# Cross-attention phase: new places for the query transpose, its evacuation and one head group's probability transpose in the TensorE and ScalarE orders

A Trainium2 kernel in raw Bass, reviewed for correctness before it was run.

## The reference

~~~python
import numpy as np
import jax
import jax.numpy as jnp
def _softmax(x, axis=-1):
    return jax.nn.softmax(x, axis=axis)
def _gelu(x):
    return jax.nn.gelu(x, approximate=True)
def _silu(x):
    return jax.nn.silu(x)
def _sigmoid(x):
    return jax.nn.sigmoid(x)
def _layernorm(x, axis=-1, eps=1e-05):
    m = jnp.mean(x, axis=axis, keepdims=True)
    v = jnp.var(x, axis=axis, keepdims=True)
    return (x - m) / jnp.sqrt(v + eps)
def _scatter_add(tgt, idx, src, axis=0):
    return tgt.at[idx].add(src)
def _segment_sum(src, seg, n):
    return jax.ops.segment_sum(src, seg, n)
kernel_name = 'mk_perceiver_d1_seqx_r2_a02c39'
def setup_inputs(seed: int=0):
    np.random.seed(seed)
    _w = jnp.asarray
    def _rec_inputs():
        import jax
        import jax.numpy as jnp
        _rk = jax.random.key(seed)
        x = -0.0003929 + 0.9999 * jax.random.normal(jax.random.fold_in(_rk, 1), (32, 32, 512), jnp.float32)
        _lenS = 32 - jax.random.randint(jax.random.fold_in(_rk, 7), (32,), 0, max(1, 32 // 4) + 1, jnp.int32)
        _lenS2 = 257 - jax.random.randint(jax.random.fold_in(_rk, 8), (32,), 0, max(1, 257 // 4) + 1, jnp.int32)
        _ctx_1024P = jax.random.normal(jax.random.fold_in(_rk, 11), (32, 16, 512), jnp.float32)
        _ctx_1024c = jax.random.dirichlet(jax.random.fold_in(_rk, 511), 0.3 * jnp.ones((16,), jnp.float32), (32, 257))
        _ctx_1024t = jnp.einsum('bsk,bkd->bsd', _ctx_1024c, _ctx_1024P)
        _ctx_1024t = _ctx_1024t * jax.lax.rsqrt(jnp.mean(jnp.square(_ctx_1024t)) + 1e-12) * 0.953939
        ctx_1024 = -1.39393e-06 + 0.999914 * (_ctx_1024t + 0.3 * jax.random.normal(jax.random.fold_in(_rk, 611), (32, 257, 512), jnp.float32))
        _validS = jnp.arange(32)[None, :] < _lenS[:, None]
        _validS2 = jnp.arange(257)[None, :] < _lenS2[:, None]
        _causal = jnp.tril(jnp.ones((32, 32), dtype=bool))
        mask_BxS2_bf1 = jnp.ones((32, 257), dtype=bool)
        return (x, ctx_1024, mask_BxS2_bf1)
    x, ctx_1024, mask_BxS2_bf1 = _rec_inputs()
    def _L0_xattn_setup():
        import jax, jax.numpy as jnp
        import numpy as np
        GAMMA = 10.0
        BASE = 10000.0
        SCALE = 64 ** (-0.5)
        NUM_HEADS = 16
        def _larope(t, seq_len):
            B, H, L, D = t.shape
            inv_freq = 1.0 / BASE ** (jnp.arange(0, D, 2, dtype=jnp.float32) / D)
            pos = GAMMA * (jnp.arange(L, dtype=jnp.float32) / float(seq_len))
            ang = pos[:, None] * inv_freq
            cos = jnp.cos(ang)
            sin = jnp.sin(ang)
            te, to = (t[..., 0::2], t[..., 1::2])
            re = te * cos - to * sin
            ro = te * sin + to * cos
            return jnp.stack([re, ro], axis=-1).reshape(t.shape)
        key = jax.random.key(seed)
        ks = jax.random.split(key, 8)
        B, Lq, Lk, D = (8, 1024, 256, 512)
        s = D ** (-0.5)
        return {'x': jax.random.normal(ks[0], (B, Lq, D), jnp.float32), 'context': jax.random.normal(ks[1], (B, Lk, D), jnp.float32), 'context_mask': jnp.ones((B, Lk), dtype=bool), 'Wq': jax.random.normal(ks[2], (D, D), jnp.float32) * s, 'bq': jnp.zeros((D,), jnp.float32), 'Wkv': jax.random.normal(ks[3], (D, 2 * D), jnp.float32) * s, 'bkv': jnp.zeros((2 * D,), jnp.float32), 'Wo': jax.random.normal(ks[4], (D, D), jnp.float32) * s, 'bo': jnp.zeros((D,), jnp.float32)}
    _L0_xattn_all = _L0_xattn_setup()
    _L0_xattn_in = {k: v for k, v in _L0_xattn_all.items() if k in ('Wq', 'bq', 'Wkv', 'bkv', 'Wo', 'bo')}
    del _L0_xattn_all
    def _L0_attn_setup():
        import jax, jax.numpy as jnp
        import numpy as np
        B, S, D, H = (2, 1024, 512, 16)
        HD = D // H
        key = jax.random.key(seed)
        k1, k2, k3 = jax.random.split(key, 3)
        x = jax.random.normal(k1, (B, S, D), dtype=jnp.float32)
        c_attn_kernel = 0.02 * jax.random.normal(k2, (3 * D, D), dtype=jnp.float32)
        c_attn_bias = jnp.zeros((3 * D,), dtype=jnp.float32)
        c_proj_kernel = 0.02 * jax.random.normal(k3, (D, D), dtype=jnp.float32)
        c_proj_bias = jnp.zeros((D,), dtype=jnp.float32)
        return {'hidden_states': x, 'c_attn_kernel': c_attn_kernel, 'c_attn_bias': c_attn_bias, 'c_proj_kernel': c_proj_kernel, 'c_proj_bias': c_proj_bias}
    _L0_attn_all = _L0_attn_setup()
    _L0_attn_in = {k: v for k, v in _L0_attn_all.items() if k in ('c_attn_kernel', 'c_attn_bias', 'c_proj_kernel', 'c_proj_bias')}
    del _L0_attn_all
    def _L0_ffn_setup():
        import jax, jax.numpy as jnp
        import numpy as np
        B, S, D, O, E, K = (4, 1024, 512, 512, 8, 2)
        key = jax.random.key(seed)
        ks = jax.random.split(key, 5)
        scale_in = 1.0 / np.sqrt(D)
        x = jax.random.normal(ks[0], (B, S, D), dtype=jnp.float32)
        gate_w = jax.random.uniform(ks[1], (E, D), jnp.float32, -scale_in, scale_in)
        gate_b = jax.random.uniform(ks[2], (E,), jnp.float32, -scale_in, scale_in)
        expert_w = jax.random.uniform(ks[3], (E, D, O), jnp.float32, -scale_in, scale_in)
        expert_b = jax.random.uniform(ks[4], (E, O), jnp.float32, -scale_in, scale_in)
        return {'x': x, 'gate_w': gate_w, 'gate_b': gate_b, 'expert_w': expert_w, 'expert_b': expert_b}
    _L0_ffn_all = _L0_ffn_setup()
    _L0_ffn_in = {k: v for k, v in _L0_ffn_all.items() if k in ('gate_w', 'gate_b', 'expert_w', 'expert_b')}
    del _L0_ffn_all
    return {'x': x, 'ctx_1024': ctx_1024, 'mask_BxS2_bf1': mask_BxS2_bf1, 'L0_xattn_Wq': _L0_xattn_in['Wq'], 'L0_xattn_bq': _L0_xattn_in['bq'], 'L0_xattn_Wkv': _L0_xattn_in['Wkv'], 'L0_xattn_bkv': _L0_xattn_in['bkv'], 'L0_xattn_Wo': _L0_xattn_in['Wo'], 'L0_xattn_bo': _L0_xattn_in['bo'], 'L0_attn_c_attn_kernel': _L0_attn_in['c_attn_kernel'], 'L0_attn_c_attn_bias': _L0_attn_in['c_attn_bias'], 'L0_attn_c_proj_kernel': _L0_attn_in['c_proj_kernel'], 'L0_attn_c_proj_bias': _L0_attn_in['c_proj_bias'], 'L0_ffn_gate_w': _L0_ffn_in['gate_w'], 'L0_ffn_gate_b': _L0_ffn_in['gate_b'], 'L0_ffn_expert_w': _L0_ffn_in['expert_w'], 'L0_ffn_expert_b': _L0_ffn_in['expert_b']}
def reference(x, ctx_1024, mask_BxS2_bf1, L0_xattn_Wq, L0_xattn_bq, L0_xattn_Wkv, L0_xattn_bkv, L0_xattn_Wo, L0_xattn_bo, L0_attn_c_attn_kernel, L0_attn_c_attn_bias, L0_attn_c_proj_kernel, L0_attn_c_proj_bias, L0_ffn_gate_w, L0_ffn_gate_b, L0_ffn_expert_w, L0_ffn_expert_b):
    import jax
    import jax.numpy as jnp
    def _L0_xattn_ref(x, context, context_mask, Wq, bq, Wkv, bkv, Wo, bo):
        import jax, jax.numpy as jnp
        import numpy as np
        GAMMA = 10.0
        BASE = 10000.0
        SCALE = 64 ** (-0.5)
        NUM_HEADS = 16
        def _larope(t, seq_len):
            B, H, L, D = t.shape
            inv_freq = 1.0 / BASE ** (jnp.arange(0, D, 2, dtype=jnp.float32) / D)
            pos = GAMMA * (jnp.arange(L, dtype=jnp.float32) / float(seq_len))
            ang = pos[:, None] * inv_freq
            cos = jnp.cos(ang)
            sin = jnp.sin(ang)
            te, to = (t[..., 0::2], t[..., 1::2])
            re = te * cos - to * sin
            ro = te * sin + to * cos
            return jnp.stack([re, ro], axis=-1).reshape(t.shape)
        B, Lq, D = x.shape
        Lk = context.shape[1]
        H = NUM_HEADS
        hd = D // H
        q = x @ Wq + bq
        kv = context @ Wkv + bkv
        k, v = jnp.split(kv, 2, axis=-1)
        q = q.reshape(B, Lq, H, hd).transpose(0, 2, 1, 3)
        k = k.reshape(B, Lk, H, hd).transpose(0, 2, 1, 3)
        v = v.reshape(B, Lk, H, hd).transpose(0, 2, 1, 3)
        q = _larope(q, Lq)
        k = _larope(k, Lk)
        scores = jnp.einsum('bhqd,bhkd->bhqk', q, k) * SCALE
        scores = jnp.where(context_mask[:, None, None, :], scores, -jnp.inf)
        attn = jax.nn.softmax(scores, axis=-1)
        out = jnp.einsum('bhqk,bhkd->bhqd', attn, v)
        out = out.transpose(0, 2, 1, 3).reshape(B, Lq, H * hd)
        return out @ Wo + bo
    def _L0_attn_ref(hidden_states, c_attn_kernel, c_attn_bias, c_proj_kernel, c_proj_bias):
        import jax, jax.numpy as jnp
        import numpy as np
        B, S, D, H = (2, 1024, 512, 16)
        HD = D // H
        b, s, d = hidden_states.shape
        qkv = hidden_states @ c_attn_kernel.T + c_attn_bias
        q, k, v = jnp.split(qkv, 3, axis=2)
        q = q.reshape(b, s, H, HD)
        k = k.reshape(b, s, H, HD)
        v = v.reshape(b, s, H, HD)
        causal = jnp.tril(jnp.ones((s, s), dtype=bool))
        neg = jnp.finfo(jnp.float32).min
        bias = jnp.where(causal, 0.0, neg).astype(jnp.float32)
        scale = 1.0 / jnp.sqrt(jnp.float32(HD))
        scores = jnp.einsum('bqhd,bkhd->bhqk', q * scale, k) + bias
        attn_weights = jax.nn.softmax(scores, axis=-1)
        attn_output = jnp.einsum('bhqk,bkhd->bqhd', attn_weights, v)
        attn_output = attn_output.reshape(b, s, d)
        out = attn_output @ c_proj_kernel.T + c_proj_bias
        return out
    def _L0_ffn_ref(x, gate_w, gate_b, expert_w, expert_b):
        import jax, jax.numpy as jnp
        import numpy as np
        B, S, D, O, E, K = (4, 1024, 512, 512, 8, 2)
        logits = jnp.einsum('bsd,ed->bse', x, gate_w) + gate_b
        if K < E:
            topv, topi = jax.lax.top_k(logits, K)
            keep = jax.nn.one_hot(topi, E, dtype=jnp.float32).sum(axis=-2)
            logits = jnp.where(keep > 0, logits, -jnp.inf)
        gate_score = jax.nn.softmax(logits, axis=-1)
        expert_out = jnp.einsum('bsd,edo->bseo', x, expert_w) + expert_b
        out = jnp.einsum('bseo,bse->bso', expert_out, gate_score)
        return out
    x = x + _L0_xattn_ref(_layernorm(x, axis=-1), ctx_1024, mask_BxS2_bf1, L0_xattn_Wq, L0_xattn_bq, L0_xattn_Wkv, L0_xattn_bkv, L0_xattn_Wo, L0_xattn_bo)
    x = x + _L0_attn_ref(_layernorm(x, axis=-1), L0_attn_c_attn_kernel, L0_attn_c_attn_bias, L0_attn_c_proj_kernel, L0_attn_c_proj_bias)
    x = x + _L0_ffn_ref(_layernorm(x, axis=-1), L0_ffn_gate_w, L0_ffn_gate_b, L0_ffn_expert_w, L0_ffn_expert_b)
    return x
_drawn_inputs = setup_inputs
def setup_inputs(seed=0):
    import zlib
    import numpy as np
    out = dict(_drawn_inputs(seed))
    spreads = {'L0_xattn_bq': (0.0, 0.1),
     'L0_xattn_bkv': (0.0, 0.1),
     'L0_xattn_bo': (0.0, 0.1),
     'L0_attn_c_attn_bias': (0.0, 0.1),
     'L0_attn_c_proj_bias': (0.0, 0.1)}
    factors = {'L0_ffn_expert_b': 3.738}
    for name, (base, spread) in spreads.items():
        noise = np.random.default_rng([zlib.crc32(name.encode()), seed]).standard_normal(out[name].shape)
        drawn = base * np.exp(spread * noise) if base else spread * noise
        out[name] = jnp.asarray(drawn.astype(out[name].dtype))
    for name, factor in factors.items():
        out[name] = (out[name] * factor).astype(out[name].dtype)
    return out
~~~

## The kernel before

This version passed the check below.

Parts that the change does not touch are left out, as marked.

~~~python
from contextlib import ExitStack
import numpy as np
import concourse.bass as bass
from concourse import mybir
F32 = mybir.dt.float32
F32R = mybir.dt.float32r
U8 = mybir.dt.uint8
U32 = mybir.dt.uint32
I32 = mybir.dt.int32
ALU = mybir.AluOpType
ACT = mybir.ActivationFunctionType
AX = mybir.AxisListType
P = 128
B, S, D, LK = 32, 32, 512, 257
H, HD = 16, 32
KC = D // P
G = H // 4
TILES = B * S // P
BT = P // S
NE = 8
LKP = LK + 1
EPS = 1e-5
X_SCALE = 64.0 ** -0.5
BLOW = 8.0
A_SCALE = float(np.float32(1.0) / np.sqrt(np.float32(HD)))
WK, WQ, WV, WO, AQ, AK, AV, AP_, E0 = range(9)
SLOT = (0, 1, 2, 3, 1, 0, 2, 3)
R_BQ, R_BV, R_BO, R_AQ, R_AK, R_AV, R_AP = range(7)
C_ID = 0
C_COSK = C_ID + P
C_SINK = C_COSK + LKP
C_COSQ = C_SINK + LKP
C_SINQ = C_COSQ + HD // 2
C_HMX = C_SINQ + HD // 2
C_HMS = C_HMX + 4
C_CAUSAL = C_HMS + 4
C_EYE = C_CAUSAL + S
C_SAME = C_EYE + S
C_ALL = C_SAME + P
SLOTS = 2 * B * S // P + NE - 1
AHEAD = 4
LAST_ROUND = (SLOTS - AHEAD + 1) // AHEAD
POOL_EXPERTS = range(2, 7)
R_BEFORE = 0
R_ONES = R_BEFORE + P
R_IOTA = R_ONES + P
R_TILE = R_IOTA + P
R_UPTO = R_TILE + NE
R_TOKEN = R_UPTO + NE * NE
R_SPARE = R_TOKEN + TILES
R_ALL = R_SPARE + 1
# ... lines 52 to 82 left out
def perceiver(nc, x_in, ctx_in, ctx_last_in, mask_in, w_in, bias_in, bias_cols_in, gate_w_in, gate_b_in,
              expert_b_in, const_in, route_in, out):
    with ExitStack() as top:
        def sem(name):
            return top.enter_context(nc.semaphore(name))
        def sbuf(stack, name, shape, dt=F32):
            return stack.enter_context(nc.sbuf_tensor(name, shape, dt))
# ... lines 90 to 106 left out
        bank = [top.enter_context(nc.psum_tensor(f"bank{i}", [P, 512], F32)) for i in range(4)]
        quad = top.enter_context(nc.psum_tensor("quad", [P, 4, 512], F32))
# ... lines 109 to 138 left out
        with ExitStack() as ph:
# ... lines 140 to 253 left out
                    if not (isinstance(b, int) and b == 0):
                        pool.wait_ge(s_last, b)
                    pool.tensor_tensor(pdiag[:], pr[:, :, LK - 1].unsqueeze(2).to_broadcast([P, G, S]), eye,
                                       ALU.mult).then_inc(s_pdiag, 1)
                def q_blocks(b, t, j):
                    pool.wait_ge(s_qt, t + 1)
                    if not (isinstance(b, int) and b < 2):
                        pool.wait_ge(s_sc, (b - 1) * G)
                    q = qt[:, :, j * S:(j + 1) * S].unsqueeze(2).to_broadcast([P, G, 4, S])
                    pool.tensor_tensor(qbd[j % 2][:].rearrange("p g (h q) -> p g h q", h=4), q, hmx,
                                       ALU.mult).then_inc(s_qbd, 1)
                pool.wait_ge(s_const, 16)
                ln_pool(pool, 0)
                k_sin(0)
                q_blocks(0, 0, 0)
                def wo_lo():
                    pool.wait_ge(s_whi, WO)
                    pool.wait_ge(s_wlo, WO - 1)
                    pool.tensor_tensor(wlo[WO][:], wraw[WO % 2][:], whi[WO][:].bitcast(F32),
                                       ALU.subtract).then_inc(s_wlo, 1)
                def body(t, last=False):
                    for j in range(BT):
                        if not (last and j == BT - 1):
                            if j < BT - 1:
                                q_blocks(t * BT + j + 1, t, j + 1)
                            else:
                                q_blocks(t * BT + BT, t + 1, 0)
                            k_sin(t * BT + j + 1)
                        p_last(t * BT + j)
                        if j == 0:
                            ln_pool(pool, t + 1)
                        if j == 0 and isinstance(t, int) and t == 0:
                            wo_lo()
                body(0)
                with pool.Fori(1, TILES - 1) as t:
                    body(t)
                body(TILES - 1, last=True)
                ln_pool(pool, TILES + 1)
            @block.scalar
            def _(act):
                def w_hi(n):
                    act.wait_ge(s_wraw[n % 2], raw_count(n))
                    act.activation(whi[SLOT[n]][:], wraw[n % 2][:], ACT.Copy).then_inc(s_whi, 1)
                def ctx_hi_at(t, j2):
                    b = t * BT + j2
                    act.wait_ge(s_ctx[j2 % 2], (t * 2 + j2 // 2 + 1) * 16)
                    if not (isinstance(b, int) and b < 2):
                        act.wait_ge(s_proj, (b - 1) * 6)
                    act.activation(chi[j2 % 2][:], craw[j2 % 2][:], ACT.Copy).then_inc(s_chi, 1)
                def k_evac(b, m):
                    act.wait_ge(s_proj, b * 6 + m + 1)
                    if m == 0 and not (isinstance(b, int) and b == 0):
                        act.wait_ge(s_kcos, b)
                        act.wait_ge(s_ksin, b)
                    act.activation(kb[:, m, :], proj[m % 3][:, 0:LKP], ACT.Identity,
                                   bias=bias_cols[:, m:m + 1]).then_inc(s_kev, 1)
                def exp(b, g):
                    n = b * G + g
                    act.wait_ge(s_sm, n + 1)
                    if not (isinstance(b, int) and b == 0):
                        act.wait_ge(s_ptp, n - G + 1)
                        if g == 0:
                            act.wait_ge(s_pdiag, b)
                    act.activation(pr[:, g, 0:LK], sm[g % 2][:], ACT.Exp, bias=nmax[:, g:g + 1], scale=-1.0,
                                   accum_out=rsum[:, g:g + 1]).then_inc(s_exp, 1)
                def pt_evac(b, g):
                    n = b * G + g
                    act.wait_ge(s_ptp, n + 1)
                    if not (isinstance(b, int) and n < 2):
                        act.wait_ge(s_av, n - 1)
                    act.activation(pt[g % 2][:], ptp[:, 0:2 * P], ACT.Copy).then_inc(s_pt, 1)
                def o_hi(b, t, j):
                    act.wait_ge(s_osum, b + 1)
                    if j == 0 and not (isinstance(t, int) and t == 0):
                        act.wait_ge(s_wo, t)
                    act.activation(othi[:, :, j * S:(j + 1) * S], osum[:], ACT.Copy).then_inc(s_ohi, 1)
                def mask_bias(b, j):
                    if not (isinstance(b, int) and b < 2):
                        act.wait_ge(s_sm, (b - 1) * G)
                    act.activation(mb[j % 2][:], maskb8[:, b, :], ACT.Copy, bias=-3e38, scale=3e38).then_inc(s_mb, 1)
                def xt_hi(t):
                    act.wait_ge(s_xtp, t + 1)
                    if not (isinstance(t, int) and t == 0):
                        act.wait_ge(s_qmm, t)
                    act.activation(xthi[:], extra.rearrange("p (c n) -> p c n", c=KC), ACT.Copy).then_inc(s_xthi, 1)
                def qt_evac(t):
                    act.wait_ge(s_qtp, t + 1)
                    if not (isinstance(t, int) and t == 0):
                        act.wait_ge(s_qbd, t * BT)
                    act.activation(qt[:], extra.rearrange("p (g n) -> p g n", g=G), ACT.Copy).then_inc(s_qt, 1)
                ctx_hi_at(0, 0)
                for c in range(KC):
                    act.wait_ge(s_wk[c], 16)
                    act.activation(whi[WK][:, c, :], wraw[0][:, c, :], ACT.Copy).then_inc(s_wkhi, 1)
                act.wait_ge(s_biask, 16)
                k_evac(0, 0)
                w_hi(WQ)
                for m in range(1, 4):
                    k_evac(0, m)
                xt_hi(0)
                act.wait_ge(s_clast, 16)
                act.activation(chi[1][:, :, 0:B], craw[1][:, :, 0:B], ACT.Copy).then_inc(s_clhi, 1)
                w_hi(WV)
                act.wait_ge(s_vl, 1)
                ctx_hi_at(0, 1)
                w_hi(WO)
                qt_evac(0)
                act.wait_ge(s_maskin, 16)
                mask_bias(0, 0)
                def body(t, last=False):
                    for j in range(BT):
                        b = t * BT + j
                        more = not (last and j == BT - 1)
                        if more:
                            k_evac(b + 1, 0)
                        if j == 3 and not last:
                            qt_evac(t + 1)
                        if j == 1:
                            xt_hi(t + 1)
                        exp(b, 0)
                        if not (j == 0 and isinstance(t, int) and t == 0):
                            o_hi(b - 1, t if j > 0 else t - 1, (j + BT - 1) % BT)
                        if more:
                            k_evac(b + 1, 1)
                        exp(b, 1)
                        if last and j == 3:
                            act.wait_ge(s_proj, B * 6)
                            w_hi(AV)
                        if more:
                            k_evac(b + 1, 2)
                        pt_evac(b, 0)
                        exp(b, 2)
                        if more:
                            k_evac(b + 1, 3)
                            mask_bias(b + 1, j + 1)
                        pt_evac(b, 1)
                        exp(b, 3)
                        if last and j == 2:
                            act.wait_ge(s_proj, B * 6 - 2)
                            w_hi(AK)
                        if not (last and j >= BT - 2):
                            ctx_hi_at(t, j + 2)
                        pt_evac(b, 2)
                        pt_evac(b, 3)
                        if last and j == 0:
                            act.wait_ge(s_qmm, TILES)
                            w_hi(AQ)
                body(0)
                with act.Fori(1, TILES - 1) as t:
                    body(t)
                body(TILES - 1, last=True)
                o_hi(B - 1, TILES - 1, BT - 1)
            @block.vector
            def _(dve):
                def w_lo(n):
                    dve.wait_ge(s_whi, n)
                    dve.tensor_tensor(wlo[SLOT[n]][:], wraw[n % 2][:], whi[SLOT[n]][:].bitcast(F32),
                                      ALU.subtract).then_inc(s_wlo, 1)
                def ctx_lo(b, j):
                    dve.wait_ge(s_chi, b + 1)
                    dve.tensor_tensor(clo[j % 2][:], craw[j % 2][:], chi[j % 2][:].bitcast(F32),
                                      ALU.subtract).then_inc(s_clo, 1)
                def ln(t, xt):
                    ln_dve_stats(dve, t, xt)
                    dve.wait_ge(s_rstd, t + 1)
                    if not (isinstance(t, int) and t == 0):
                        dve.wait_ge(s_xtp, t)
                    dve.tensor_scalar(xn[:], xt, mv[:, 0:1], rstd[:, 0:1], ALU.subtract,
                                      ALU.mult).then_inc(s_xn, 1)
                def xt_lo(t):
                    dve.wait_ge(s_xthi, t + 1)
                    dve.tensor_tensor(xtlo[:], extra.rearrange("p (c n) -> p c n", c=KC), xthi[:].bitcast(F32),
                                      ALU.subtract).then_inc(s_xtlo, 1)
                def q_rope(t):
                    dve.wait_ge(s_qmm, t + 1)
                    if not (isinstance(t, int) and t == 0):
                        dve.wait_ge(s_qtp, t)
                    dve.tensor_tensor(qb[:], extra, bias[:, R_BQ, :], ALU.add).then_inc(s_qb, 1)
                    dve.wait_ge(s_qb, t + 1)
                    qv = qb[:].rearrange("p (a i) -> p a i", i=16)
                    dve.tensor_tensor(qcos[:].rearrange("p (a i) -> p a i", i=16), qv, cosq, ALU.mult)
                    dve.tensor_tensor(qsin[:].rearrange("p (a i) -> p a i", i=16), qv, sinq,
                                      ALU.mult).then_inc(s_qcos, 1)
                    dve.wait_ge(s_qcos, t + 1)
                    ev, od = slice(0, D // 2), slice(D // 2, D)
                    dve.tensor_tensor(qr[:, :, 0:64], qcos[:, ev].rearrange("p (g n) -> p g n", g=G),
                                      qsin[:, od].rearrange("p (g n) -> p g n", g=G), ALU.subtract)
                    dve.tensor_tensor(qr[:, :, 64:128], qsin[:, ev].rearrange("p (g n) -> p g n", g=G),
                                      qcos[:, od].rearrange("p (g n) -> p g n", g=G), ALU.add).then_inc(s_qr, 1)
                def k_cos(b):
                    dve.wait_ge(s_kev, (b + 1) * 4)
                    dve.tensor_tensor(kcos[:], kb[:], cosk, ALU.mult).then_inc(s_kcos, 1)
                def k_rotate(b, j):
                    dve.wait_ge(s_kcos, b + 1)
                    dve.wait_ge(s_ksin, b + 1)
                    if not (isinstance(b, int) and b < 2):
                        dve.wait_ge(s_sc, (b - 1) * G)
                    pairs = kr[j % 2][:].rearrange("p (a two) n -> p a two n", two=2)
                    for half in range(2):
                        rows = slice(half * 64, half * 64 + 64)
                        dve.tensor_tensor(pairs[0:64, :, half, :], kcos[rows, 0:2, :], ksin[rows, 2:4, :], ALU.subtract)
                        last = dve.tensor_tensor(pairs[64:128, :, half, :], ksin[rows, 0:2, :], kcos[rows, 2:4, :], ALU.add)
                    last.then_inc(s_kr, 1)
                def v_evac(b, j, c):
                    dve.wait_ge(s_proj, b * 6 + 4 + c + 1)
                    if c == 0 and not (isinstance(b, int) and b < 2):
                        dve.wait_ge(s_av, (b - 1) * G)
                    dve.tensor_tensor(v[j % 2][:, c, :], proj[(4 + c) % 3][:], bias[:, R_BV, :],
                                      ALU.add).then_inc(s_vev, 1)
                def masked(b, j, g):
                    n = b * G + g
                    dve.wait_ge(s_sc, n + 1)
                    if g == 0:
                        dve.wait_ge(s_mb, b + 1)
                    if not (isinstance(b, int) and n < 2):
                        dve.wait_ge(s_exp, n - 1)
                    dve.memset(tick[:, g:g + 1], 0.0)
                    dve.tensor_tensor_reduce(sm[g % 2][:], score[g % 2][:, 0:LK], mb[j % 2][:], -BLOW, 3.4e38,
                                             ALU.add, ALU.min, nmax[:, g:g + 1]).then_inc(s_sm, 1)
                def norm(b, g):
                    n = b * G + g
                    dve.wait_ge(s_exp, n + 1)
                    dve.reciprocal(rinv[:, g:g + 1], rsum[:, g:g + 1]).then_inc(s_rinv, 1)
                    dve.wait_ge(s_rinv, n + 1)
                    dve.tensor_scalar(pr[:, g, 0:LK], pr[:, g, 0:LK], rinv[:, g:g + 1], None,
                                      ALU.mult).then_inc(s_norm, 1)
                def o_sum(b):
                    dve.wait_ge(s_last, b + 1)
                    dve.tensor_tensor(olast[:], plast.rearrange("p (g q) -> p g q", g=G),
                                      vlast[:, :, b].unsqueeze(2).to_broadcast([P, G, S]), ALU.mult).then_inc(s_olast, 1)
                    dve.wait_ge(s_olast, b + 1)
                    dve.tensor_tensor(osum[:], av.rearrange("p (g q) -> p g q", g=G), olast[:], ALU.add).then_inc(s_osum, 1)
                def o_lo(b, j):
                    dve.wait_ge(s_ohi, b + 1)
                    dve.tensor_tensor(otlo[:, :, j * S:(j + 1) * S], osum[:],
                                      othi[:, :, j * S:(j + 1) * S].bitcast(F32), ALU.subtract).then_inc(s_olo, 1)
                def add_out(t):
                    dve.wait_ge(s_wo, t + 1)
                    dve.tensor_tensor(x[:, t, :], extra, x[:, t, :], ALU.add).then_inc(s_xwo, 1)
                    dve.wait_ge(s_xwo, t + 1)
                    dve.tensor_tensor(x[:, t, :], x[:, t, :], bias[:, R_BO, :], ALU.add).then_inc(s_xb, 1)
                ctx_lo(0, 0)
                for c in range(KC):
                    dve.wait_ge(s_wkhi, c + 1)
                    dve.tensor_tensor(wlo[WK][:, c, :], wraw[0][:, c, :], whi[WK][:, c, :].bitcast(F32),
                                      ALU.subtract).then_inc(s_wklo, 1)
                dve.wait_ge(s_x0, 16)
                dve.wait_ge(s_zero, 1)
# ... lines 502 to 570 left out
            def _(pe):
# ... lines 572 to 580 left out
                def q_product(t):
                    pe.wait_ge(s_xtlo, t + 1)
                    mm3(pe, extra, lambda c: xthi[:, c, :], lambda c: xtlo[:, c, :],
                        lambda c: whi[WQ][:, c, :], lambda c: wlo[WQ][:, c, :]).then_inc(s_qmm, 1)
                def q_transposed(t):
                    pe.wait_ge(s_qr, t + 1)
                    for g in range(G):
                        last = pe.transpose(extra[:, g * P:(g + 1) * P], qr[:, g, :], ident)
                    last.then_inc(s_qtp, 1)
                def wk_chunk(c):
                    pe.wait_ge(s_wklo, c + 1)
                def k_product(b, j, m):
                    if m == 0:
                        pe.wait_ge(s_clo, b + 1)
                    if not (isinstance(b, int) and b == 0 and m < 3):
                        if m == 0:
                            pe.wait_ge(s_kev, b * 4)
                        elif m < 3:
                            pe.wait_ge(s_vev, b * 2 - 2 + m)
                        else:
                            pe.wait_ge(s_kev, b * 4 + 1)
                    mm3(pe, proj[m % 3][:, 0:LKP],
                        lambda c: whi[WK][:, c, m * P:(m + 1) * P], lambda c: wlo[WK][:, c, m * P:(m + 1) * P],
                        lambda c: chi[j % 2][:, c, :], lambda c: clo[j % 2][:, c, :],
                        before=wk_chunk if isinstance(b, int) and b == 0 and m == 0 else None).then_inc(s_proj, 1)
                def v_product(b, j, u, part):
                    psum = proj[(4 + u) % 3][:]
                    if part == 0:
                        pe.wait_ge(s_kev, b * 4 + 2 + u)
                    for c in (0, 1) if part == 0 else (2, 3):
                        hi, lo = (a[j % 2][:, c, u * P:(u + 1) * P] for a in (chi, clo))
                        pe.matmul(psum, hi, whi[WV][:, c, :], start=(c == 0), stop=False)
                        pe.matmul(psum, hi, wlo[WV][:, c, :], start=False, stop=False)
                        last = pe.matmul(psum, lo, whi[WV][:, c, :], start=False, stop=(c == KC - 1))
                    if part == 1:
                        last.then_inc(s_proj, 1)
                def scores(b, j, g):
                    n = b * G + g
                    if g == 0:
                        pe.wait_ge(s_kr, b + 1)
                        pe.wait_ge(s_qbd, b + 1)
                    if not (isinstance(b, int) and n < 2):
                        pe.wait_ge(s_sm, n - 1)
                    pe.matmul(score[g % 2][:, 0:LK], qbd[j % 2][:, g, :], kr[j % 2][:, g, 0:LK],
                              start=True, stop=True).then_inc(s_sc, 1)
                def probs_transposed(b, g):
                    n = b * G + g
                    pe.wait_ge(s_norm, n + 1)
                    if not (isinstance(b, int) and n == 0):
                        pe.wait_ge(s_pt, n)
                    for c in range(2):
                        last = pe.transpose(ptp[:, c * P:(c + 1) * P], pr[:, g, c * P:(c + 1) * P], ident)
                    last.then_inc(s_ptp, 1)
                def attend(b, t, j, g):
                    n = b * G + g
                    pe.wait_ge(s_pt, n + 1)
                    if g == 0:
                        pe.wait_ge(s_vev, b * 2 + 2)
                        if not (isinstance(b, int) and b == 0):
                            pe.wait_ge(s_osum, b)
                    for c in range(2):
                        for h in range(4):
                            cols = slice(h * HD, h * HD + HD)
                            last = pe.matmul(av[cols, g * S:(g + 1) * S],
                                             v[j % 2][:, c, g * P + h * HD:g * P + h * HD + HD],
                                             pt[g % 2][:, c * P + h * S:c * P + h * S + S], start=(c == 0), stop=(c == 1))
                    last.then_inc(s_av, 1)
                def last_spread(b):
                    pe.wait_ge(s_pdiag, b + 1)
                    pe.matmul(plast, const[:, C_SAME:C_SAME + P], pdiag[:].rearrange("p g q -> p (g q)"),
                              start=True, stop=True).then_inc(s_last, 1)
                def self_product(u):
                    if u == 0:
                        pe.wait_ge(s_xtlo, TILES + 1)
                    pe.wait_ge(s_wlo, AQ + u)
                    if u == 0:
                        pe.wait_ge(s_kev, B * 4)
                    else:
                        pe.wait_ge(s_vev, B * 2 - 2 + u)
                    w = SLOT[AQ + u]
                    mm3(pe, bank[u][:], lambda c: xthi[:, c, :], lambda c: xtlo[:, c, :],
                        lambda c: whi[w][:, c, :], lambda c: wlo[w][:, c, :]).then_inc((s_qp, s_kp, s_vp)[u], 1)
                def out_product(t):
                    pe.wait_ge(s_olo, t * BT + BT)
                    if isinstance(t, int) and t == TILES - 1:
                        pe.wait_ge(s_xtlo, TILES + 1)
                    else:
                        pe.wait_ge(s_qt, t + 2)
                    pe.wait_ge(s_wlo, WO)
                    mm3(pe, extra, lambda c: othi[:, c, :], lambda c: otlo[:, c, :],
                        lambda c: whi[WO][:, c, :], lambda c: wlo[WO][:, c, :]).then_inc(s_wo, 1)
                for m in range(4):
                    k_product(0, 0, m)
                pe.wait_ge(s_const, 16)
                xn_transposed(0)
                pe.wait_ge(s_wlo, WQ)
                q_product(0)
                pe.wait_ge(s_wlo, WV)
                pe.wait_ge(s_cllo, 1)
                for g in range(G):
                    last = mm3(pe, ptp[:, g * B:(g + 1) * B],
                               lambda c: whi[WV][:, c, g * P:(g + 1) * P], lambda c: wlo[WV][:, c, g * P:(g + 1) * P],
                               lambda c: chi[1][:, c, 0:B], lambda c: clo[1][:, c, 0:B])
                last.then_inc(s_vl, 1)
                v_product(0, 0, 0, 0)
                v_product(0, 0, 0, 1)
                q_transposed(0)
                v_product(0, 0, 1, 0)
                v_product(0, 0, 1, 1)
                pe.wait_ge(s_vlsb, 1)
                def body(t, first=False, last=False):
                    for j in range(BT):
                        b = t * BT + j
                        more = not (last and j == BT - 1)
                        if more:
                            k_product(b + 1, j + 1, 0)
                        scores(b, j, 0)
                        if not (first and j == 0):
                            last_spread(b - 1)
                        if j == 1:
                            xn_transposed(t + 1)
                        if j == 3 and not last:
                            q_transposed(t + 1)
                        if more:
                            k_product(b + 1, j + 1, 1)
                        scores(b, j, 1)
                        if more:
                            k_product(b + 1, j + 1, 2)
                        else:
                            self_product(0)
                        probs_transposed(b, 0)
                        if j == 0 and not first:
                            out_product(t - 1)
                        scores(b, j, 2)
                        if more:
                            k_product(b + 1, j + 1, 3)
                        probs_transposed(b, 1)
                        scores(b, j, 3)
                        if more:
                            v_product(b + 1, j + 1, 0, 0)
                        else:
                            self_product(1)
                        attend(b, t, j, 0)
                        if more:
                            v_product(b + 1, j + 1, 0, 1)
                        probs_transposed(b, 2)
                        attend(b, t, j, 1)
                        if more:
                            v_product(b + 1, j + 1, 1, 0)
                        probs_transposed(b, 3)
                        attend(b, t, j, 2)
                        if more:
                            v_product(b + 1, j + 1, 1, 1)
                        if j == 1 and not last:
                            q_product(t + 1)
                        attend(b, t, j, 3)
                body(0, first=True)
                with pe.Fori(1, TILES - 1) as t:
                    body(t)
                body(TILES - 1, last=True)
                last_spread(B - 1)
                self_product(2)
                out_product(TILES - 1)
        with ExitStack() as ph:
            def sb(name, shape, dt=F32):
                return sbuf(ph, name, shape, dt)
            bias = [craw[r // 2][:].rearrange("p c n -> p (c n)")[:, r % 2 * D:(r % 2 + 1) * D] for r in range(4)]
            qkv = [sb(f"{n}_self", [P, D]) for n in "qkv"]
            qt = sb("qt2", [P, H, S])
            kt = sb("kt2", [P, H, S])
            kbd = sb("kbd", [P, H, P])
            pbd = wraw[0][:].rearrange("p c (h n) -> p (c h) n", n=P)
            sm = sb("sm2", [P, G * BT, S])
            smax = sb("smax2", [P, G * BT])
            ssum = sb("ssum2", [P, G * BT])
            sinv = sb("sinv2", [P, G * BT])
            othi = sb("othi2", [P, G, P], F32R)
            otlo = sb("otlo2", [P, G, P], F32R)
            stats3 = sb("stats3", [P, 6])
            mv3 = sb("mv3", [P, 2])
            vareps3 = sb("vareps3", [P, 1])
            rstd3 = sb("rstd3", [P, 1])
            xn3 = sb("xn3", [P, D])
            expert_lo = sb("expert_lo", [P, NE, KC, D], F32R)
            route_c = wraw[0][:].rearrange("p c n -> p (c n)")[:, 0:R_ALL]
            gate_w = sb("gate_w", [P, KC, NE])
            x3t = sb("x3t", [P, KC, P])
            gate_b = sb("gate_b", [P, NE])
            expert_b = sm[0:NE].rearrange("p a k -> p (a k)")
            logits = sb("logits", [P, TILES, NE])
            top8 = sb("top8", [P, TILES, 8])
            idx8 = sb("idx8", [P, TILES, 8], U32)
            expert_of = sb("expert_of", [P, SLOTS], I32)
            gather_row = sb("gather_row", [P, SLOTS], U32)
            add_row = sb("add_row", [P, SLOTS], U32)
            gather_at = [sb(f"gather_at{i}", [P, 1], U32) for i in range(AHEAD)]
            add_at = [sb(f"add_at{i}", [P, 1], U32) for i in range(2)]
            pool_tick = sb("pool_tick", [1, 8])
            used = [R_ALL, 0]
            def carve(*shape, raw=1):
                n = int(np.prod(shape))
                a = wraw[raw][:].rearrange("p c n -> p (c n)")[:, used[raw]:used[raw] + n]
                used[raw] += n
                return a.rearrange("p (a b) -> p a b", b=shape[1]) if len(shape) == 2 else a
            gap, gexp, gden = (carve(TILES, raw=0) for _ in range(3))
            gtop = carve(TILES, 2, raw=0)
            gates = carve(TILES, NE, raw=0)
            slot_gate = carve(SLOTS, raw=0)
            spare = carve(SLOTS, raw=0)
            K2 = 2 * TILES
            chosen = carve(K2, NE)
            kept = carve(TILES + 1, NE)
            prod = carve(K2, NE)
            rank, place, tile_of, whole = carve(K2), carve(K2), carve(K2), carve(K2)
            more = carve(NE, NE)
            tiles, upto, start = carve(NE), carve(NE, NE), carve(NE)
            cum = carve(NE)
            past = carve(SLOTS, NE)
            expert_f = carve(SLOTS)
            in_tile = carve(K2, SLOTS)
            payload = carve(K2, 2 * SLOTS)
            at_place = kbd
            gates_t = [qkv[0][0:NE, :], qkv[1][0:NE, :]]
            xg = [qkv[2], x3t[:].rearrange("p c n -> p (c n)"), xn, xn3]
            expert_raw = expert_lo[:].bitcast(F32)
            expert_hi = wparts
            eyhi, eylo = [xthi, othi], [xtlo, otlo]
            ysb = [qt[:].rearrange("p h q -> p (h q)"), kt[:].rearrange("p h k -> p (h k)")]
            (s_gw, s_gb, s_eb, s_qsb, s_ksb, s_vsb,
             s_qt, s_kt, s_kbd, s_sc, s_causal, s_max, s_msub, s_exp, s_sum, s_sinv, s_norm, s_ptp, s_pbd, s_av, s_ohi,
             s_olo, s_cp, s_xpb, s_xo) = (sem(n) for n in (
                 "gate_w_in", "gate_b_in", "expert_b_in", "self_q_in_sbuf", "self_k_in_sbuf",
                 "self_v_in_sbuf", "self_q_by_batch_d", "self_k_by_batch_d", "self_k_blocks_done", "self_scores_done",
                 "self_scores_masked", "self_max_done", "self_less_max", "self_exp_done", "self_sum_done",
                 "self_sum_inverted", "self_probs_normed", "self_probs_t_done", "self_probs_blocks_done",
                 "self_attn_done",
                 "self_attn_hi_done", "self_attn_lo_done", "self_out_proj_done", "self_x_with_bias",
                 "self_x_with_out_proj"))
            (s_stats3, s_mv3, s_var3, s_rstd3, s_xn3, s_x3t, s_x3d, s_ntp, s_lgp, s_lg, s_ew, s_route_c, s_padded) = (
                sem(n) for n in (
                    "ffn_ln_stats_done", "ffn_ln_mv_done", "ffn_ln_var_done", "ffn_ln_rstd_done", "ffn_ln_xn_done",
                    "ffn_xn_t_in_sbuf", "ffn_xn_stored", "ffn_xn_t_done", "logits_done", "logits_in_sbuf",
                    "expert_weights_in", "route_constants_in", "kept_padded"))
            (s_top, s_idx, s_rt, s_gexp, s_kept, s_rank, s_placed, s_quotient, s_at_place, s_gates, s_gtp, s_gt, s_bias, s_xbias,
             s_payload, s_table, s_experts, s_rows, s_init) = (sem(n) for n in (
                 "top_found", "top_index_found", "route_steps", "gate_exp_done", "kept_done", "ranks_done",
                 "places_done", "quotients_done", "place_onehots_done", "gates_done", "gates_t_done", "gates_t_in_sbuf",
                 "expert_bias_done", "x_with_expert_bias", "payload_done", "slot_table_done", "slot_experts_done",
                 "slot_rows_done", "out_initialised"))
            s_gather = [sem(f"slot_tokens_in{i}") for i in range(AHEAD)]
# ... lines 831 to 834 left out
            x3_d = nc.dram_tensor("ffn_xn_scratch", [B * S, D], F32, kind="Internal").ap()
# ... lines 836 to 1052 left out
            def _(dve):
# ... lines 1054 to 1153 left out
                T = TILES - 1
# ... lines 1155 to 1281 left out
            def _(pe):
# ... lines 1283 to 1298 left out
                def scores(t):
# ... lines 1300 to 1306 left out
                    last.then_inc(s_sc, 1)
                def probs_transposed(t):
                    pe.wait_ge(s_norm, t + 1)
                    four_transposes(b_xt, sm[:].rearrange("p a k -> p (a k)")).then_inc(s_ptp, 1)
# ... lines 1311 to 1341 left out
                def body(t, depth=2, last=False):
                    qkv_product(t, 0)
                    if depth >= 2:
                        probs_transposed(t - 1)
                    qkv_product(t, 1)
                    if depth == 1:
                        scores(t - 1)
                    qkv_product(t, 2)
                    if depth == 1:
                        probs_transposed(t - 1)
                    attend(t - 1)
                    scores(t)
# ... lines 1354 to 1366 left out
                T = TILES - 1
                probs_transposed(T)
                x3_transposed(T - 1)
                attend(T)
# ... lines 1371 to 1438 left out
def kernel(**inputs):
# ... lines 1440 to 1473 left out
    args = [nc.dram_tensor(k, v.shape, _mybir.dt.from_np(v.dtype), kind="ExternalInput").ap() for k, v in arrays.items()]
    out = nc.dram_tensor("out_dram", [B * S + P, D], _mybir.dt.float32, kind="ExternalOutput").ap()
# ... lines 1476 to 1479 left out
~~~

## The change

The change reorders two in-order instruction streams inside the cross-attention loop without touching any arithmetic. The next tile's query transpose and its ScalarE evacuation move from the front of the fourth batch of a tile to its middle, so that the first scores, exponentials and key evacuations do not queue behind them. In the second batch, the first probability transpose moves behind the third score product, so TensorE has ready work while the normalised probabilities are still being made. All semaphores and their counts stay as they were.

~~~diff
--- before.py
+++ after.py
@@ -365,10 +365,8 @@
                         b = t * BT + j
                         more = not (last and j == BT - 1)
                         if more:
                             k_evac(b + 1, 0)
-                        if j == 3 and not last:
-                            qt_evac(t + 1)
                         if j == 1:
                             xt_hi(t + 1)
                         exp(b, 0)
                         if not (j == 0 and isinstance(t, int) and t == 0):
@@ -382,8 +380,10 @@
                         if more:
                             k_evac(b + 1, 2)
                         pt_evac(b, 0)
                         exp(b, 2)
+                        if j == 3 and not last:
+                            qt_evac(t + 1)
                         if more:
                             k_evac(b + 1, 3)
                             mask_bias(b + 1, j + 1)
                         pt_evac(b, 1)
@@ -698,21 +698,24 @@
                         if not (first and j == 0):
                             last_spread(b - 1)
                         if j == 1:
                             xn_transposed(t + 1)
-                        if j == 3 and not last:
-                            q_transposed(t + 1)
                         if more:
                             k_product(b + 1, j + 1, 1)
                         scores(b, j, 1)
                         if more:
                             k_product(b + 1, j + 1, 2)
                         else:
                             self_product(0)
-                        probs_transposed(b, 0)
+                        if j != 1:
+                            probs_transposed(b, 0)
                         if j == 0 and not first:
                             out_product(t - 1)
                         scores(b, j, 2)
+                        if j == 1:
+                            probs_transposed(b, 0)
+                        if j == 3 and not last:
+                            q_transposed(t + 1)
                         if more:
                             k_product(b + 1, j + 1, 3)
                         probs_transposed(b, 1)
                         scores(b, j, 3)
~~~

## The check

The check is the build for the chip, then a run in the instruction-level simulator with its race detector on. The run must end, and the outputs must be finite and agree with the reference within bounds. The ways it can end:

A. it passes
B. a data race: two accesses to the same memory (SBUF, PSUM or DRAM) that nothing orders, a PSUM bank conflict among them
C. a semaphore race: a wait that different increments can meet, or an increment or clear that is not ordered with a wait and can change what the wait sees
D. deadlock or hang: instructions wait on each other for ever, whether the build finds the cycle, the simulator stops, or the run times out
E. NaN or inf turns up in an output or on the way
F. wrong values: finite, but they differ from the reference by more than the check allows
G. a read of memory that was never written or still holds another tile's data, or an access out of bounds
H. the build refuses the kernel: no space, an operand or instruction that the hardware rules do not allow, or a check of the builder such as low-precision accumulation
I. the chip stops the program with an error

## The review, before the run

Write b = 4t + j and n = 4b + g.

**Deadlock at j == 3 (highest risk).** TensorE now runs `k_product(b+1,1)`, `scores(b,1)`, `k_product(b+1,2)`, `probs_transposed(b,0)`, `scores(b,2)`, then `q_transposed(t+1)`. ScalarE runs `exp(b,0)` through `exp(b,2)`, then `qt_evac(t+1)`, then `k_evac(b+1,3)`.
- What ScalarE needs before `qt_evac`: `pt_evac(b,0)` needs `s_ptp` 4b+1, and `exp(b,2)` needs `s_sm` 4b+3, which comes from `scores(b,2)`. TensorE issues both producers before `q_transposed`.
- What TensorE needs before `q_transposed`: `s_norm` 4b+1, `s_pt` 4b, `s_sm` 4b+1 and `s_vev` 2b+2. On ScalarE these need only `exp(b,0)` and older work.
- What follows `q_transposed` on TensorE: `k_product(b+1,3)` waits `s_kev` 4(b+1)+1, and `probs_transposed(b,1)` waits `s_pt` 4b+1. Both are met by ScalarE work ahead of `qt_evac`. No cycle.

**GpSimd behind the later `s_qt`.** At j == 3 it runs `q_blocks(b+1, t+1, 0)`, which waits `s_qt` t+2, then `k_sin(b+1)` and `p_last(b)`.
- `k_sin` needs all four key chunks, as `k_cos` does with `s_kev, (b + 1) * 4`. `k_evac(b+1,3)` was already behind `exp(b,2)`, so GpSimd's later work gains no new predecessor that matters.
- `exp(b,0)` needs `s_pdiag` b, and `k_evac(b+1,0)` needs `s_ksin` b+1. GpSimd produces both in the previous trip.
- `s_qbd` feeds `scores(b+1,0)` one trip later.

**VectorE order (body not shown).** `q_rope(t+1)` feeds `s_qr`. The old order already needed it before `scores(b,1)` at j == 3; the new order asks for it later, which is weaker. Shown VectorE code waits on `s_qtp` only in `q_rope`, for the previous tile. `k_rotate(b+1)` follows `k_cos(b+1)`, which was already downstream of `k_product(b+1,3)`.

**j == 1.** `scores(b,2)` waits `s_sm` 4b+1. `probs_transposed(b,0)` waits `s_norm` 4b+1, which comes through `exp(b,0)` and so already implies that count. Putting the score first adds no blocking condition. `score[0]` is free once `masked(b,0)` has incremented `s_sm`. `masked(b,2)` waits `s_exp` 4b+1 before it overwrites `sm[0]`.

**`extra`.** `q_transposed` waits `s_qr`, after `q_rope` has read the bank. `qt_evac` waits `s_qtp`. The next writer, `out_product(t)` at j == 0 of the next tile, waits `pe.wait_ge(s_qt, t + 2)`, an explicit wait that does not lean on ScalarE's old order.

**`qt`.** `qt_evac(t+1)` waits `s_qbd` 4(t+1). For t = 0 that is 4: one block before the loop plus those at j = 0, 1, 2. Readers wait `s_qt`.

**`ptp`, `pr`, `pt`.** `probs_transposed(b,0)` still waits `s_pt` 4b before it overwrites `ptp`. `exp(b+1,0)` still waits `s_ptp` 4b+1. `pt_evac` still waits `s_av` n−1.

**PSUM banks.** The Trainium skill's page "PSUM — Partial Sum Buffer" says two engines in one bank and quadrant collide even on different columns, so `plast`, whose declaration is not shown, matters. `attend(b,…,0)` waits `s_osum`, which fits sharing with `av`. If it shares with `ptp`, the transpose still waits on the same norm, only later. No accumulation group is open in `extra` or `ptp` when these transposes run.

**Counts and ends.** One `s_qtp` and one `s_qt` increment per tile remain. Both moved calls carry `not last`, and `q_transposed(0)`/`qt_evac(0)` stay in the prologue. At j == 1 exactly one of the two `probs_transposed(b, 0)` calls is emitted, so `s_ptp` stays at four per batch. Each semaphore involved has one incrementing engine.

**Numerics, shapes, initialisation.** Same operands and same values; nothing new is allocated or read.

Least trusted: the new `qt_evac` spot at j == 3, since it joins four engines and the VectorE loop order is only inferred.

Chances: A 0.92, B 0.025, C 0.005, D 0.035, E 0.003, F 0.005, G 0.003, H 0.003, I 0.001.

Forecast: A

## The result

The version passed the check.

## An earlier try

An earlier version of this change deadlocked:

~~~text
DeadlockException: Deadlock detected!
simulate(): machine quiescent with 8 timeline(s) still parked — deadlock:
  core 0 I-1242: parked on SemWait { wait: SyncWait { sync_type: semaphore, id: 158, ant_name: Some("attn_hi_done"), wait_mode: sem_ge_imm, wait_value: Some(3), wait_reg: None }, receive_overhead_ns: 7 }
  core 0 I-1244: parked on DeviceAcquire { device: Engine { engine: DVE, component: WAIT_STAGE }, role: OTHER, parts: DeviceParts { mask: 65535, mode: 0 } }
  core 0 I-1246: parked on DeviceAcquire { device: Engine { engine: DVE, component: WAIT_STAGE }, role: OTHER, parts: DeviceParts { mask: 65535, mode: 0 } }
  core 0 I-1248: parked on DeviceAcquire { device: Engine { engine: DVE, component: WAIT_STAGE }, role: OTHER, parts: DeviceParts { mask: 65535, mode: 0 } }
  core 0 I-185: parked on SemWait { wait: SyncWait { sync_type: semaphore, id: 168, ant_name: Some("q_t_in_sbuf"), wait_mode: sem_ge_imm, wait_value: Some(2), wait_reg: None }, receive_overhead_ns: 8 }
  core 0 I-2551: parked on SemWait { wait: SyncWait { sync_type: semaphore, id: 154, ant_name: Some("probs_normed"), wait_mode: sem_ge_imm, wait_value: Some(13), wait_reg: None }, receive_overhead_ns: 12 }
[cut]
~~~

From that version to this one:

~~~diff
--- before.py
+++ after.py
@@ -360,35 +360,35 @@
                 qt_evac(0)
                 act.wait_ge(s_maskin, 16)
                 mask_bias(0, 0)
                 def body(t, last=False):
                     for j in range(BT):
                         b = t * BT + j
                         more = not (last and j == BT - 1)
                         if more:
                             k_evac(b + 1, 0)
-                        if j == 3 and not last:
-                            qt_evac(t + 1)
                         if j == 1:
                             xt_hi(t + 1)
                         exp(b, 0)
                         if not (j == 0 and isinstance(t, int) and t == 0):
                             o_hi(b - 1, t if j > 0 else t - 1, (j + BT - 1) % BT)
                         if more:
                             k_evac(b + 1, 1)
                         exp(b, 1)
                         if last and j == 3:
                             act.wait_ge(s_proj, B * 6)
                             w_hi(AV)
                         if more:
                             k_evac(b + 1, 2)
                         pt_evac(b, 0)
                         exp(b, 2)
+                        if j == 3 and not last:
+                            qt_evac(t + 1)
                         if more:
                             k_evac(b + 1, 3)
                             mask_bias(b + 1, j + 1)
                         pt_evac(b, 1)
                         exp(b, 3)
                         if last and j == 2:
                             act.wait_ge(s_proj, B * 6 - 2)
                             w_hi(AK)
                         if not (last and j >= BT - 2):
@@ -705,24 +705,24 @@
                         if more:
                             k_product(b + 1, j + 1, 2)
                         else:
                             self_product(0)
                         if j != 1:
                             probs_transposed(b, 0)
                         if j == 0 and not first:
                             out_product(t - 1)
                         scores(b, j, 2)
+                        if j == 1:
+                            probs_transposed(b, 0)
                         if j == 3 and not last:
                             q_transposed(t + 1)
                         if more:
                             k_product(b + 1, j + 1, 3)
-                        if j == 1:
-                            probs_transposed(b, 0)
                         probs_transposed(b, 1)
                         scores(b, j, 3)
                         if more:
                             v_product(b + 1, j + 1, 0, 0)
                         else:
                             self_product(1)
                         attend(b, t, j, 0)
                         if more:
                             v_product(b + 1, j + 1, 0, 1)
~~~

## Which parts matter

Each of these was run through the same check:

- the change without its part at lines 369 to 370 (from `if j == 3 and not last:`) of the kernel before: deadlocked ("DeadlockException: Deadlock detected! / simulate(): machine quiescent with 8 timeline(s) still parked — deadlock: /   core 0 I-1248: parked on SemWait { wait: SyncWait { sync_type: semaphore, id: 158, ant_name: Some("attn_hi_done"), wait_mode: sem_ge_imm, wait_value: Some(3), wait_reg: None }, receive_overhead_ns: 7 }")
- the change without its part at lines 386 to 386 (from `if more:`) of the kernel before: deadlocked ("DeadlockException: Deadlock detected! / simulate(): machine quiescent with 5 timeline(s) still parked — deadlock: /   core 0 I-1263: parked on SemWait { wait: SyncWait { sync_type: semaphore, id: 146, ant_name: Some("k_sin_done"), wait_mode: sem_ge_imm, wait_value: Some(5), wait_reg: None }, receive_overhead_ns: 11 }")
- the change without its part at lines 702 to 703 (from `if j == 3 and not last:`) of the kernel before: failed with a data race ("PsumBankConflict: PSUM bank conflict (core 0): Activation READ(quad) and the earlier PE WRITE(quad) both use PSUM bank 6, partitions 0-31, and nothing orders them: the earlier instruction is PE instruction #556 and engine Activation is only synchronized with PE instructions through #552. Two engines may not access one 2048-byte PSUM bank within the same 32-partition quadrant at the same time, reads included and whether or not their bytes overlap (here partitions 0-127 on PE and 0-127 on Activation): the bank is one single-ported RAM per partition and the")

## Why

Write b = 4t + j. The trip the runs speak of is b = 3 (t = 0, j = 3).

**The deadlock one slip away.** In the earlier try TensorE already had `q_transposed(t + 1)` behind `probs_transposed(b, 0)` and `scores(b, j, 2)`. ScalarE still had `qt_evac(t + 1)` at the front.
- ScalarE order in trip 3: `k_evac(4,0)`, `qt_evac(1)`, `exp(3,0)`, `o_hi(2)`.
- TensorE order: `probs_transposed(3,0)`, `scores(3,2)`, `q_transposed(1)`.
- `qt_evac(1)` waits `s_qtp` 2, which only `q_transposed(1)` gives. TensorE stood earlier, at `probs_transposed(3,0)`: the message has `probs_normed` 13, which is n + 1 for n = 12.
- `norm(3,0)` must supply that count. It waits for `exp(3,0)`, which stands behind `qt_evac(1)` on ScalarE. The circle is closed.
- VectorE was parked on `attn_hi_done` 3, which is `o_lo(2)`. The `o_hi(2)` it needs also stands behind `qt_evac(1)`.
- The wait on `q_t_in_sbuf` 2 fits GpSimd's `q_blocks(4,1,0)`. The other shown wait for 2, `out_product(0)`, comes a trip later on TensorE, which had not got there.

**What cures it.** `qt_evac(t + 1)` now follows `exp(b, 2)`, so everything TensorE needs ahead of `q_transposed` is ahead of `qt_evac` on ScalarE. With the old front copy kept, the run stopped again on `attn_hi_done` 3, although the j == 1 transpose was already in its final place. The second difference between the two versions is therefore not enough, and the ScalarE move is needed.

**Exactly one evacuation.** With the new copy left out, the loop never raises `s_qt` above the prologue's 1. GpSimd then stops at `pool.wait_ge(s_qt, t + 1)` in `q_blocks(4,1,0)`, ahead of `k_sin(4)`. The parked `k_sin_done` 5 is what `k_sin(4)` would have given.

**Exactly one transpose.** With the old `q_transposed` kept as well, the first copy meets `s_qtp` 2, so nothing holds `qt_evac(1)` for the second. The numbers can be counted, taking 12 matmuls per `mm3` and 4 transposes in `xn_transposed` (both bodies are left out):
- The prologue is 48 + 4 + 12 + 48 + 24 + 4 = 140.
- Trips 0 to 2 are 116 + 133 + 117, which gives 506.
- In trip 3, `scores(3,2)` is #552, and the second copy's four transposes are #553 to #556.

That is the reported gap exactly: ScalarE knows TensorE through #552, by way of `exp(3,2)`, and reads the bank that #556 writes. In the passing version the only copy raises `s_qtp`, and `act.wait_ge(s_qtp, t + 1)` orders the read.

**The bank afterwards.** The next writer of `extra`, `out_product(t)`, keeps `pe.wait_ge(s_qt, t + 2)`. It never relied on ScalarE's old place.

**The move at j == 1.** `scores(b, j, 2)` waits `s_sm` 4b+1, which `probs_transposed(b, 0)` already implied through `exp(b,0)`. One of the two conditional calls is emitted per trip, so `s_ptp` still rises by four per batch.

**Not settled.** The j == 1 move was not left out on its own, and the earlier placement behind `k_product(b + 1, j + 1, 3)` was not run alone. The earlier try did get past trip 1 of the first tile with it. A `qt_evac` placed between `exp(b, 0)` and `exp(b, 2)` was not run. Whether the new order saves time is not shown.

## On a chip

The page "PSUM — Partial Sum Buffer" says the chip does not arbitrate two engines in one bank and quadrant: it raises an error, and colliding reads mostly return wrong data. By the code, the moved evacuation is ordered by `s_qtp` and `s_qt` rather than by timing, so nothing shown makes it depend on simulator timing. No run on a chip is shown, and neither is any gain in speed.

## The review in hindsight

The forecast was right. The deciding step was the first section: it listed what TensorE needs before `q_transposed` and set that against what ScalarE has ahead of `qt_evac(t+1)`. That is exactly the relation the earlier try broke, and the review also named this spot as the least trusted.

One statement there was too narrow: "On ScalarE these need only `exp(b,0)` and older work." In the earlier try VectorE was parked on `attn_hi_done` 3, that is `o_lo(2)`, while `probs_normed` 13 was still missing. `exp(3,0)` had not run, so VectorE could not have passed `norm(3,0)`. On that in-order engine, `o_lo(2)` therefore stands before `norm(3,0)`, and `o_hi(2)`, which follows `exp(3,0)` on ScalarE, is needed too. The VectorE loop is left out, so the review could not read this, and it did say that order was only inferred. The conclusion survives because `qt_evac` stands behind `o_hi` as well.

The semaphore-count and `extra` paragraphs hold up. The run without the new evacuation and the run with the doubled transpose fail in the ways those lines imply; the run with the front evacuation kept fails as the first section implies.

## What to carry to other kernels

When a producer moves later in one in-order engine's stream, list everything now ahead of it. Check that no consumer waiting for it on another engine stands ahead of work those items need, because moving only one side of such a pair deadlocked here. When a call is moved, count that it is emitted once: a missing copy starved a later wait, and a doubled one let the reader pass on the first copy's increment, with nothing to order the read after the second copy's writes to the bank.
